# A change to a kernel

A Trainium2 kernel in raw Bass. Each change is traced through the code before it is run; then its result is given, and at the end why.

## The inputs

From the reference program:

~~~python
kernel_name = 'mk_prb_d1_jaxref_r8_83dc16'
~~~

The reference program's inputs, by name, type and shape:

~~~text
L0_attn_hidden_states: float32 [4, 1024, 256]
L0_attn_w_q: float32 [256, 256]
L0_attn_w_k: float32 [256, 256]
L0_attn_w_v: float32 [256, 256]
L0_attn_w_o: float32 [256, 256]
L0_attn_eg_w1: float32 [64, 256]
L0_attn_eg_b1: float32 [64]
L0_attn_eg_w2: float32 [1, 64]
L0_attn_eg_b2: float32 [1]
L0_attn_memory_gate: float32 [16]
L0_attn_fine_memories: float32 [4, 16, 16, 16]
L0_attn_fine_memory_norms: float32 [4, 16, 16]
L0_ffn_gate_weight: float32 [8, 256]
L0_ffn_w_gate: float32 [8, 176, 256]
L0_ffn_w_up: float32 [8, 176, 256]
L0_ffn_w_down: float32 [8, 256, 176]
L0_ffn_sw_gate: float32 [352, 256]
L0_ffn_sw_up: float32 [352, 256]
L0_ffn_sw_down: float32 [256, 352]
~~~

## The kernel

This version passes the check below. Parts that the changes do not touch are left out, as marked.

~~~python
import numpy as np
import concourse.bass as bass
from concourse import mybir
from collections import Counter
from contextlib import ExitStack
F32 = mybir.dt.float32
F32R = mybir.dt.float32r
BF16 = mybir.dt.bfloat16
I32 = mybir.dt.int32
ALU = mybir.AluOpType
ACT = mybir.ActivationFunctionType
AX = mybir.AxisListType
P = 128
B, SEQ, H = 4, 1024, 256
T = B * SEQ
NTA = T // P
NT = SEQ // P
NS = 2
ST = SEQ // NS
TS = ST // P
KC = H // P
NH, HD, NM = 16, 16, 4
# ... lines 23 to 25 left out
E, F, FS = 8, 176, 352
TOP = 2
# ... lines 28 to 31 left out
NP = NH // 2
# ... lines 33 to 39 left out
SF = (P, P, FS - 2 * P)
STEPS = ((0, 2), (1, 2), (0, 0), (0, 1), (1, 0), (1, 1))
HSLOT = {(s, f): 3 if (s, f) == (1, 2) else f for s, f in STEPS}
NBLK = TOP * T // P + E - 1
# ... lines 44 to 55 left out
    def sem(name):
        return scope.enter_context(nc.semaphore(name))
# ... lines 58 to 62 left out
def chain(eng, done, before=0):
    links = [0]
    def link(ins):
        links[0] += 1
        ins.then_inc(done, 1)
        eng.wait_ge(done, before + links[0])
    return link, links
TOKEN_LINKS = 15
REGION = T + P
SCATTERED = 16 * TOP * NT
def tokens_phase(nc, d, c, w):
    with ExitStack() as scope:
        sb, bank, sem = places(nc, scope)
# ... lines 76 to 78 left out
        x_in = [x.rearrange(by_tile, t=NT) for x in (sk_old, v_old[:, 0:NT * H])]
        xn = [x.rearrange(by_tile, t=NT) for x in (sq_old, v_old[:, NT * H:])]
        hT_size = (len(SF) + 1) * ST
        q_old, k_old = (c[n][:, :, :].rearrange("p g n -> p (g n)") for n in ("q_half", "k_half"))
        xT = [q_old[:, i * KC * SEQ:(i + 1) * KC * SEQ].rearrange("p (k n) -> p k n", k=KC) for i in range(2)]
        hT = [k_old[:, i * hT_size:(i + 1) * hT_size].rearrange("p (f n) -> p f n", f=len(SF) + 1)
              for i in range(2)]
        silu, hf = (x[:, :, :] for x in c["parts"]["q"])
        stage_d = c["parts"]["k"][0][0:FC, :, :].rearrange("p k n -> p (k n)")
        stage_w, stage_q = c["mem_rows"][:, :], sb("stage_q", [P, Q_PIECE])
        n_sg, n_su, n_sd = KC * (FS + E), KC * FS, len(SF) * H
# ... lines 90 to 94 left out
        sd = of_shared(2 * (n_sg + n_su), n_sd, len(SF))
# ... lines 96 to 99 left out
        base_sb = c["x_in"][:, :, :].rearrange("p (s t) c -> p s t c", s=NS)
        stats = sb("stats", [P, NT, 6])
        meanvar = sb("meanvar", [P, NT, 2])
        tick, tick_p, tick_s = sb("tick", [P, 1]), sb("tick_p", [P, 1]), sb("tick_s1", [P, 1])
        ln_eps, half_neg, neg = sb("ln_eps", [P, NT]), sb("half_neg", [P, NT]), sb("neg", [P, NT])
# ... lines 105 to 109 left out
        ones_bf, before_bf = sb("ones_bf", [P, P], BF16), sb("before_bf", [P, P], BF16)
# ... lines 111 to 136 left out
        ps_a = [bank(f"t_a{i}") for i in range(2)]
        ps_g = [bank(f"t_g{i}") for i in range(2)]
        ps_u = [bank(f"t_u{i}") for i in range(2)]
        ps_y = [bank(f"t_y{i}") for i in range(2)]
        s_const, s_sw, s_swh, s_swl, s_pro = (
# ... lines 142 to 147 stand in the diff
        s_xT, s_xh, s_xl = sem("t_xT"), sem("t_xh"), sem("t_xl")
        s_g, s_u, s_silu, s_gu, s_hh, s_hl, s_y, s_base = (
            sem("t_g"), sem("t_u"), sem("t_silu"), sem("t_gu"), sem("t_hh"), sem("t_hl"), sem("t_y"),
            sem("t_base"))
        s_lgT, s_lg, s_mask, s_pre, s_pos, s_slot = (
# ... lines 153 to 159 left out
        POOL_LINKS = 3
        NB = NS * len(SF)
        per_batch = [
            (s_stage, 48), (s_bst[0], 16), (s_bst[1], 16), (s_mv, 1),
            (s_rstd, 1), (s_xn, NT), (s_xT, NS * KC), (s_xh, NS * KC), (s_xl, NS * KC), (s_g, NB),
# ... lines 165 to 176 stand in the diff
        pieces = (("wb", stage_w, W_PIECE), ("wqkv", stage_q[:, :], Q_PIECE),
                  ("wd", stage_d[:, :], D_PIECE))
        x_tok = d["x_tok"].rearrange("(b t p) c -> b p t c", t=NT, p=P)
        xn_d = d["xn"].rearrange("(b t p) c -> b p t c", t=NT, p=P)
        base_d = d["base"].rearrange("(s t p) c -> s p t c", t=TS, p=P)
        block = scope.enter_context(nc.Block())
        @block.sync
        def _(sp):
            def tokens(u, index):
                sp.dma_start(x_in[u][:, :, :], x_tok[bass.ds(index, 1), :, :, :]
# ... lines 187 to 197 stand in the diff
                         ).then_inc(s_sw, 16)
            sp.dma_start(st_d[0:SF[2], 2, :], d["sd_t"][2 * P:FS, :]).then_inc(s_sw, 16)
            for it in range(B // 2):
                for u in range(2):
                    b = it * 2 + (2 + u)
                    sp.wait_ge(s_base, b * 2 * NS)
                    if b == B + 1:
                        sp.wait_ge(s_xst[0], 32)
# ... lines 206 to 208 left out
                    if b <= B:
                        tokens(1 - u, b - 1)
# ... lines 211 to 218 left out
                    sp.dma_start(xn_d[bass.ds(b - 2, 1), :, :, :].rearrange("b p t c -> p (b t) c"),
                                 xn[u][:, :, :]).then_inc(s_xst[u], 16)
                    for s in range(NS):
# ... lines 222 to 224 left out
                        sp.dma_start(base_d[bass.ds((b - 2) * NS + s, 1), :, :, :]
                                     .rearrange("s p t c -> p (s t) c"), base_sb[:, s, :, :]
                                     ).then_inc(s_bst[s], 16)
            for u in range(2):
                sp.wait_ge(s_xst[u], (B // 2 + 1) * 16)
                sp.wait_ge(s_sc[u], B // 2 * SCATTERED)
# ... lines 231 to 243 stand in the diff
                    for s in range(NS):
                        pe.wait_ge(s_xn, b * NT + (s + 1) * TS)
                        for kc in range(KC):
                            if s:
# ... lines 248 to 251 left out
                            for j in range(TS):
                                mm = pe.transpose(ps_a[kc][:, j * P:(j + 1) * P],
                                                  xn[u][:, s * TS + j, kc * P:(kc + 1) * P],
                                                  c["ident"][:, :])
                            mm.then_inc(s_xT, 1)
                    def hidden(k):
                        s, f = STEPS[k]
                        sup = slice(s * ST, (s + 1) * ST)
                        rows = SF[f] + (E if f == 2 else 0)
# ... lines 261 to 268 left out
                        rows = SF[f]
# ... lines 270 to 275 left out
                    def logits(s):
# ... lines 277 to 280 left out
                        for j in range(TS):
                            mm = pe.matmul(ps_a[s][:, j * E:(j + 1) * E],
                                           silu[SF[2]:SF[2] + E, s, j * P:(j + 1) * P],
                                           c["ident"][SF[2]:SF[2] + E, SF[2]:SF[2] + E],
                                           start=True, stop=True)
                        mm.then_inc(s_lgT, 1)
                    def down(s):
                        pe.wait_ge(s_hl, b * NB + 4 + 2 * s)
                        for j in range(TS):
                            if j % 2 == 0:
                                pe.wait_ge(s_base, b * 2 * NS + 2 * s + j // 2 - 1)
                            for f in range(len(SF)):
                                mm = three(pe, ps_y[j // 2][:, (j % 2) * H:(j % 2 + 1) * H],
                                           [hT[i][0:SF[f], HSLOT[s, f], j * P:(j + 1) * P] for i in range(2)],
                                           [sd[i][0:SF[f], f, :] for i in range(2)],
                                           f == 0, f == len(SF) - 1)
                            if j % 2:
                                mm.then_inc(s_y, 1)
                    def early_rows():
# ... lines 300 to 302 left out
                        for j in range(KC):
                            for i in range(TS):
# ... lines 305 to 307 left out
                    def early_projections():
# ... lines 309 to 317 left out
                        for t in range(TS):
                            for kc in range(KC):
                                at = kc * 3 * H + 2 * H
                                mm = three(pe, ps_a[t // 2][:, (t % 2) * H:(t % 2 + 1) * H],
                                           [a_xT[i][:, kc, t * P:(t + 1) * P] for i in range(2)],
# ... lines 323 to 328 stand in the diff
                        for i in range(NT):
                            mm = pe.matmul(ps_a[0][:, (i + 1) * E:(NT + 1) * E], ones_bf[:, :],
# ... lines 331 to 336 stand in the diff
                    hidden(2)
                    logits(1)
# ... lines 339 to 344 stand in the diff
                        early_rows()
                    down(1)
                    if b == B + 1:
# ... lines 348 to 374 stand in the diff
                                           ACT.Copy).then_inc(s_xh, 1)
                    def silu_of(k):
                        s, f = STEPS[k]
                        act.wait_ge(s_g, b * NB + k + 1)
# ... lines 379 to 381 left out
                        ins = act.activation(silu[0:SF[f], k % 2, :], ps_g[k % 2][0:SF[f], :], ACT.Silu)
                        if f == 2:
                            ins = act.activation(silu[SF[2]:SF[2] + E, s, :],
                                                 ps_g[k % 2][SF[2]:SF[2] + E, :], ACT.Copy)
                        ins.then_inc(s_silu, 1)
                    def high(k):
# ... lines 388 to 390 left out
                        act.activation(hT[0][0:SF[f], HSLOT[s, f], :], hf[0:SF[f], k % 2, :], ACT.Copy).then_inc(s_hh, 1)
                    def logits_out(s):
                        act.wait_ge(s_lgT, b * NS + s + 1)
                        act.wait_ge(s_slot, b)
# ... lines 395 to 400 stand in the diff
                    logits_out(0)
                    silu_of(2)
                    high(1)
                    logits_out(1)
# ... lines 405 to 407 left out
                    for part, st, size in pieces:
                        act.activation(w[part][0][:, bass.ds((b - 2) * size, size)], st, ACT.Copy).then_inc(s_wh, 1)
                    silu_of(4)
                    high(3)
                    high(4)
# ... lines 413 to 422 stand in the diff
            act.wait_ge(s_hl, (B + 2) * NB)
            act.wait_ge(s_tab, TO_BLOCKS)
            for i, (what, j) in enumerate(EARLY):
                ps = (ps_g + ps_u)[i]
# ... lines 427 to 432 left out
            for t in range(TS):
# ... lines 434 to 437 left out
        def _(dve):
            dve.memset(ones_bf[:, :], 1.0)
            dve.memset(mask[:, NT, :], 0.0)
            dve.memset(c["run"][:, :], 0.0)
            dve.memset(ln_eps[:, :], LN_EPS)
# ... lines 443 to 451 stand in the diff
                dve.memset(tick[:, :], 0.0)
                for t in range(NT):
# ... lines 454 to 465 stand in the diff
                dve.wait_ge(s_wl, (B + 2) * 3)
                def per_block(x):
                    return x.unsqueeze(1).broadcast_to([P, NI, E])
                table(dve.tensor_tensor(tail_f[:, :], c["run"][:, :], c["region"][:, :], ALU.add))
                dve.tensor_copy(tail_i[:, :], tail_f[:, :]).then_inc(s_tail, 1)
                table(dve.tensor_scalar(count_f[:, :], c["run"][:, :], float(P - 1), None, ALU.add))
# ... lines 472 to 479 left out
                dve.wait_ge(s_sc[0], B // 2 * SCATTERED)
                dve.wait_ge(s_xst[0], (B // 2 + 1) * 16)
# ... lines 482 to 485 left out
                table(dve.tensor_tensor(tmp[:, :, :], oh[:, :, :], per_block(first[:, 0:E]), ALU.mult))
# ... lines 487 to 491 left out
                table(dve.tensor_scalar(start[:, :], start[:, :], float(P), None, ALU.mult))
                table(dve.scalar_tensor_tensor(start[:, :], blk_e[:, :], float(REGION), start[:, :], ALU.mult, ALU.add))
# ... lines 494 to 498 left out
                for j in reversed(range(UNROLL + 1)):
                    table(dve.scalar_tensor_tensor(pack[:, :], pack[:, :], float(E), digit[j], ALU.mult, ALU.add))
                table(dve.tensor_copy(c["pack"][:, :], pack[:, :]))
                table(dve.tensor_copy(c["start"][:, :], start[:, :]))
            def early_sums():
                for i, (what, j) in enumerate(EARLY):
                    to = c[{"q": "sqT", "k": "skT"}[what]][:, j, 0:ST]
                    dve.wait_ge(p_elu, i + 1)
                    if what == "q":
                        dve.scalar_tensor_tensor(to, e_elu[:, i % 2, :], 1.0, to, ALU.min, ALU.add,
                                                 accum_out=c["qsum"][:, j, 0:1]).then_inc(p_sum, 1)
                    else:
                        dve.scalar_tensor_tensor(to, e_elu[:, i % 2, :], 1.0, to, ALU.min, ALU.add
                                                 ).then_inc(p_sum, 1)
            def token_tables():
                dve.wait_ge(s_hl, (B + 2) * NB)
                table(dve.scalar_tensor_tensor(shift_e[:, :], first[:, 0:E], float(P), c["region"][:, :],
                                              ALU.mult, ALU.subtract))
                table(dve.tensor_tensor(moved[:, :, :], c["picks"][:, :, :, :].rearrange("p k t e -> p (k t) e"),
                                       shift_e[:, :].unsqueeze(1).broadcast_to([P, TOP * NTA, E]), ALU.mult))
# ... lines 519 to 521 left out
                table(dve.tensor_scalar(moved_s[:, :], moved_s[:, :], float(2 * P), None, ALU.add))
                table(dve.tensor_copy(c["from"][:, :], moved_s[:, :]))
                dve.wait_ge(s_exp, 1)
                for k in range(TOP):
                    table(dve.tensor_tensor(exs[:, k, :, :], c["picks"][:, k, :, :], ex[:, :, :], ALU.mult))
# ... lines 527 to 529 left out
                table(dve.scalar_tensor_tensor(z[:, 3, :], z[:, 2, :], 1e-20, z[:, 3, :], ALU.mult, ALU.add))
                table(dve.reciprocal(z[:, 2, :], z[:, 3, :]))
                for k in range(TOP):
                    table(dve.tensor_tensor(c["cw"][:, k, :], z[:, k, :], z[:, 2, :], ALU.mult))
            for it in range(B // 2):
                for u in range(2):
                    b = it * 2 + (2 + u)
# ... lines 537 to 543 left out
                    def rows_of(k):
# ... lines 545 to 548 left out
                        dve.tensor_tensor(hf[0:SF[f], k % 2, :], ps_u[k % 2][0:SF[f], :],
                                          silu[0:SF[f], k % 2, :], ALU.mult).then_inc(s_gu, 1)
                    def low(k):
                        s, f = STEPS[k]
                        dve.wait_ge(s_hh, b * NB + k + 1)
                        dve.tensor_tensor(hT[1][0:SF[f], HSLOT[s, f], :], hf[0:SF[f], k % 2, :],
                                          hT[0][0:SF[f], HSLOT[s, f], :].bitcast(F32), ALU.subtract).then_inc(s_hl, 1)
                    def residual(s):
                        for j in range(2):
                            dve.wait_ge(s_y, b * 2 * NS + 2 * s + j + 1)
                            dve.wait_ge(s_bst[s], b * 16)
                            t = s * TS + 2 * j
# ... lines 561 to 566 stand in the diff
                    if b <= B:
                        norm_stats(b + 1, 1 - u, it * 16 + (32 + 16 * u))
                    rows_of(2)
                    low(1)
                    def over_experts(x):
# ... lines 572 to 580 left out
                    link(dve.tensor_tensor(r_b[:, :, :], r_b[:, :, :], by_rank, ALU.mult))
# ... lines 582 to 584 left out
                    link(dve.scalar_tensor_tensor(r_b[:, :, :], picks[0], -3e38, logit[:, :, :],
                                                  ALU.mult, ALU.add))
# ... lines 587 to 589 left out
                    link(dve.tensor_tensor(r_c[:, :, :], r_c[:, :, :], by_rank, ALU.mult))
# ... lines 591 to 605 left out
                    link(dve.tensor_tensor(pos[:, :, :], pos[:, :, :],
                                           c["region"][:, :].unsqueeze(1).broadcast_to([P, NT, E]), ALU.add))
                    dve.tensor_tensor(r_b[:, :, :], picks[0], pos[:, :, :], ALU.mult)
                    link(dve.tensor_tensor(r_c[:, :, :], picks[1], pos[:, :, :], ALU.mult))
# ... lines 610 to 612 left out
                    if it:
                        dve.wait_ge(s_sc[u], it * SCATTERED)
                    dve.tensor_copy(slot_i[u][:, :, :], slot_f[:, :, :]).then_inc(s_slot, 1)
                    for n, (part, st, size) in enumerate(pieces):
                        at = bass.ds((b - 2) * size, size)
                        dve.wait_ge(s_wh, b * 3 + n + 1)
                        dve.tensor_tensor(w[part][1][:, at], st, w[part][0][:, at].bitcast(F32),
# ... lines 620 to 637 left out
        def _(pool):
            for signal, count in per_batch:
                pool.sem_inc(signal, 2 * count)
            for signal, count in per_pass:
                pool.sem_inc(signal, count)
            pool.wait_ge(s_neg, 1)
            def scale_and_shift(b):
                link, links = chain(pool, s_pool, b * POOL_LINKS)
                pool.wait_ge(s_mv, b + 1)
                link(pool.tensor_tensor(varp[:, :], meanvar[:, :, 1], ln_eps[:, :], ALU.add))
                link(pool.tensor_tensor(rstd[:, :], varp[:, :], half_neg[:, :], ALU.pow))
# ... lines 649 to 662 stand in the diff
                    for t in range(NT):
                        for k in range(TOP):
                            pool.indirect_dma_start(
                                d["rows"], bass.IndirectOffsetOnAxis(ap=slot_i[u][:, k, t:t + 1], axis=0),
                                xn[u][:, t, :], None).then_inc(s_sc[u], 16)
                            if b <= B and k:
                                pool.wait_ge(s_sc[u], it * SCATTERED + 16 * TOP * (t + 1))
TABLE_LINKS = 0
MEMORY_AT = 4
def experts_phase(nc, d, c, w):
    with ExitStack() as scope:
        sb, bank, sem = places(nc, scope)
# ... lines 675 to 685 left out
        tick_s = sb("tick_s", [P, 1])
# ... lines 687 to 695 left out
        mem_high, mem_row = (x[:, :, :].rearrange("p k n -> p (k n)")[:, 0:NP * MV]
                             .rearrange("p (g n) -> p g n", g=NP) for x in c["parts"]["q"])
        lows = {"q": c["parts"]["q"][1][:, :, :], "k": sb("k_low", [P, KC, ST])[:, :, :]}
# ... lines 699 to 702 left out
        def _(sp):
            def fetch(j, buf):
                at = sp.value_load(c["start"][0:1, j], min_val=0, max_val=E * REGION - P)
# ... lines 706 to 710 left out
            for to, name in ((mem[:, :, 0:NM * HD], "mem"), (mem[:, :, NM * HD:NM * (HD + 1)], "mem_norms")):
                sp.dma_start(to, d[name].rearrange("p (g n) -> p g n", g=NP)).then_inc(s_mem, 16)
            sp.dma_start(c["x_in"][:, :, :], d["xn"][0:NT * P, :].rearrange("(t p) c -> p t c", p=P)
                         ).then_inc(c["s_x"], 16)
            with sp.Fori(0, SLOTS // UNROLL) as it:
                for u in range(UNROLL):
                    n = it * UNROLL + (u + 4)
# ... lines 718 to 731 left out
        def _(pe):
# ... lines 733 to 738 left out
            for m in range(KC):
                mm = pe.matmul(ps_h[1][:, 0:NM], c["before"][:, :], c["norms"][:, m, :],
# ... lines 741 to 755 left out
            with pe.Fori(0, SLOTS // UNROLL) as it:
                word = pe.value_load(c["pack"][0:1, bass.ds(it, 1)], min_val=0, max_val=E ** (UNROLL + 2) - 1)
# ... lines 758 to 761 left out
                for u in range(UNROLL):
                    n = it * UNROLL + (u + 4)
# ... lines 764 to 774 left out
                    pe.wait_ge(s_ga[(u + 2) % UNROLL], it * 16 + (16 if u < 2 else 32))
# ... lines 776 to 786 left out
        def _(act):
# ... lines 788 to 790 left out
            act.activation(tick_s[:, :], c["lane"][:, :], ACT.Silu)
# ... lines 792 to 794 left out
            def blocks(it):
                for u in range(UNROLL):
                    n = it * UNROLL + (u + 4)
                    q, o = u % 2, (u - 1) % 2
                    act.wait_ge(s_up, n + 1)
                    act.activation(silu[q][:, :], ps_up[q][:, 0:F], ACT.Silu).then_inc(s_silu, 1)
# ... lines 801 to 806 left out
            for it in range(MEMORY_AT):
                blocks(it)
                if it == 0:
                    for what in ("q", "k"):
                        act.activation(c["parts"][what][0][:, :, :].bitcast(F32R),
# ... lines 812 to 814 left out
            with act.Fori(MEMORY_AT, SLOTS // UNROLL) as it:
                blocks(it)
        @block.vector
        def _(dve):
            link, _ = chain(dve, s_tab)
            dve.memset(c["before"][:, :], 1.0).then_inc(s_ones, 1)
            for q in range(2):
                link(dve.memset(h_sb[q][:, :], 0.0))
            for i in range(2):
                ins = (dve.tensor_scalar(hb[0][i][:, :, :], c["ident"][0:FC, :].unsqueeze(1).broadcast_to([FC, 2, P]),
                                       0.0, None, ALU.mult))
# ... lines 826 to 835 left out
            def result(n, q, stored):
                dve.wait_ge(s_dn, n - 1)
                dve.wait_ge(s_yst[q], stored)
                dve.tensor_copy(y_sb[q][:, :], ps_y[q][:, 0:H]).then_inc(s_y, 1)
            with dve.Fori(0, SLOTS // UNROLL) as it:
                for u in range(UNROLL):
                    n = it * UNROLL + (u + 4)
# ... lines 843 to 845 left out
                    dve.tensor_tensor(h_sb[q][:, :], ps_up[q][:, F:2 * F], silu[q][:, :],
                                      ALU.mult).then_inc(s_h, 1)
# ... lines 848 to 850 left out
                    result(n, q, it * 32 + 16 + (16 if u >= 2 else 0))
# ... lines 852 to 856 left out
        def _(pool):
# ... lines 858 to 866 left out
            for n, what in enumerate(("q", "k")):
                pool.wait_ge(s_high, n + 1)
                both = [c["parts"][what][0][:, :, :], lows[what]]
                link(pool.tensor_tensor(both[1], sums[what][:, :, 0:ST], both[0], ALU.subtract))
                for g in range(PP):
                    for r in range(2):
                        for slot, i in enumerate((0, 1, 0) if what == "q" else (0, 0, 1)):
# ... lines 874 to 888 left out
            pool.tensor_tensor(coarse_m, coarse_m, c["alive"][:, NM:NM + 1].unsqueeze(2).broadcast_to([P, NP, HD]),
                               ALU.mult).then_inc(s_mdone, 1)
# ... lines 891 to 895 left out
            for r in range(2):
                to = [(of_fine[:, :, n, r, :], slice(n * HD, (n + 1) * HD)) for n in range(NM)]
                to += [(mem_rows[:, :, CF + r * HD:CF + (r + 1) * HD], slice(NM * (HD + 1), MV - 1)),
                       (of_norms[:, :, 0:NM, r], slice(NM * HD, NM * (HD + 1))),
                       (of_norms[:, :, NM:NM + 1, r], slice(MV - 1, MV))]
                for out, z in to:
                    link(pool.tensor_tensor(out, mem_high[:, :, z],
                                            c["hi_of"][:, r:r + 1].unsqueeze(2).broadcast_to([P, NP, z.stop - z.start]),
                                            ALU.mult))
                link(pool.tensor_tensor(mem_row, mem[:, :, :],
                                        c["lo_of"][:, r:r + 1].unsqueeze(2).broadcast_to([P, NP, MV]), ALU.mult))
                for out, z in to:
                    link(pool.tensor_tensor(out, out, mem_row[:, :, z], ALU.add))
def attention_order():
    order = [("xT", 1, 1, 0), ("xT", 1, 1, 1)] + [("norms", 1, 0, j) for j in range(NB3)]
    order += [("q", 1, 1, 0), ("q", 1, 1, 1)]
    tiles = [(b, t) for b in range(1, B + 1) for t in range(NT)]
    for i, (b, t) in enumerate(tiles):
# ... lines 914 to 926 left out
        if i:
            order.append(("fine", *tiles[i - 1], 0))
        order += [("coarseT", b, t, 0), ("scores", b, t, 2), ("scores", b, t, 3)]
        if i:
            order.append(("fine", *tiles[i - 1], 1))
# ... lines 932 to 934 left out
        if i > 1:
            order.append(("oproj", *tiles[i - 2], 0))
        if i + 1 < len(tiles):
            order += [("norms", *tiles[i + 1], j) for j in range(NB3)]
# ... lines 939 to 949 left out
        if i:
            order.append(("outT", *tiles[i - 1], 0))
# ... lines 952 to 959 left out
TURN = {use: n for n, use in enumerate(RING)}
def attention_phase(nc, d, c, w):
    with ExitStack() as scope:
        sb, bank_, sem = places(nc, scope)
        x_in = c["x_in"]
# ... lines 965 to 967 left out
        parts = {"q": c["parts"]["q"], "k": c["parts"]["k"] + [sb("k_part1", [P, KC, ST])]}
# ... lines 969 to 972 left out
        ones = c["before"]
        st = {what: [c[f"{what}_half"][:, :, :], sb(f"{what}_st1", [P, NP, ST], F32R)[:, :, :]]
              for what in ("q", "k")}
        part_of = {what: [x[:, :, :].bitcast(F32R) for x in parts[what]] for what in ("q", "k")}
# ... lines 977 to 1001 left out
        s_gexp, s_pro, s_pdve = sem("a_gexp"), sem("a_pro"), sem("a_pdve")
# ... lines 1003 to 1005 left out
        s_x = c["s_x"]
# ... lines 1007 to 1014 left out
        s_ph, s_pl, s_st = ({what: sem(f"a_{n}_{what}") for what in ("q", "k")} for n in ("ph", "pl", "st"))
# ... lines 1016 to 1023 left out
        a_batch = [
            (s_x, 16), (s_tick, NT), (s_qtot, 1), (s_yc, NT),
# ... lines 1026 to 1038 left out
        first_half = [(s_xh, KC), (s_xl, KC), (s_v, TS), (s_elu, 2 * KC), (s_elu_used, 2 * KC), (s_sq, KC), (s_sk, KC)]
        first_half += [(ready[n], KC) for n in ("xT", "q", "k")] + [(ready["v"], TS)]
# ... lines 1041 to 1049 left out
        elu_turn = {x: i for i, x in enumerate(elus)}
# ... lines 1051 to 1071 left out
        out_v = d["out"].rearrange("(b s t p) c -> b s p t c", s=NS, t=TS, p=P)
        block = scope.enter_context(nc.Block())
        @block.sync
        def _(sp):
            def fetch(b):
                sp.dma_start(x_in[:, :, :], x_src[b - 1:b, :, :, :].rearrange("b p t c -> p (b t) c")
                             ).then_inc(s_x, 16)
            def half(s):
                return slice(s * TS, (s + 1) * TS)
# ... lines 1081 to 1083 left out
            def store(b, s):
                since(sp, s_sum, b * NT + (s + 1) * TS)
                sp.dma_start(out_v[b - 1, s, :, :, :], total[:, half(s), :]).then_inc(s_out[s], 16)
            def stack(what, b, s):
                since(sp, s_pl[what], b * NS + s + 1)
                since(sp, ready["scores"], (b - 1) * 4 * NT + (s + 1) * 4 * TS)
                for g in range(PP):
                    for r in range(2):
                        for slot, i in enumerate((0, 1, 0) if what == "q" else (0, 0, 1)):
                            sp.dma_start(st[what][s][64 * r + HD * slot:64 * r + HD * (slot + 1), g:NP:PP, :]
                                         .bitcast(F32),
                                         parts[what][i][(2 * g + r) * HD:(2 * g + r + 1) * HD, :, :]
# ... lines 1096 to 1117 left out
        def _(pe):
            def walk(items):
                for item in items:
                    what, b, n, j = item
                    if item == ("norms", 1, 0, 0):
                        since(pe, s_pro, 1)
# ... lines 1124 to 1126 left out
                    tok, col = slice(t * P, (t + 1) * P), slice(t % TS * P, (t % TS + 1) * P)
# ... lines 1128 to 1130 left out
                    if what == "xT":
                        since(pe, s_x, bb * 16 + 16)
                        for i in range(TS):
                            mm = pe.transpose(ps[:, i * P:(i + 1) * P],
                                              x_in[:, n * TS + i, j * P:(j + 1) * P], c["ident"][:, :])
# ... lines 1136 to 1142 left out
                    elif what == "v":
                        since(pe, s_xl, bb * NS * KC + (t // TS + 1) * KC)
                        for kc in range(KC):
                            at = kc * 3 * H + 2 * H
                            mm = three(pe, ps[:, 0:H], [xT[i][:, kc, (t % TS) * P:(t % TS + 1) * P] for i in range(2)],
# ... lines 1148 to 1153 left out
                    elif what == "norms":
                        since(pe, s_st["q"], b * NS * STACKED + (t // TS + 1) * STACKED)
                        for i, g in enumerate(range(j * BP, min((j + 1) * BP, NP))):
                            mm = pe.matmul(ps[:, i * WN:(i + 1) * WN], st["q"][t // TS][:, g, col],
                                           mem_st[:, g, :],
                                           start=True, stop=True)
                    elif what == "keys":
                        since(pe, s_sk, b * NS * KC + (t // TS + 1) * KC)
                        for m in range(KC):
                            mm = pe.transpose(ps[:, m * P:(m + 1) * P], skT[:, m, tok], c["ident"][:, :])
                    elif what == "scores":
                        since(pe, s_st["k"], b * NS * STACKED + (t // TS + 1) * STACKED)
                        two = [ps, use_bank(pe, (what, b, n, j + 1))]
                        for i in range(PP):
                            g = (j // 2) * PP + i
                            for r in range(2):
                                rows = slice(64 * r, 64 * r + 3 * HD)
                                mm = pe.matmul(two[r][:, i * P:(i + 1) * P], st["k"][t // TS][rows, g, col],
                                               st["q"][t // TS][rows, g, col], start=True, stop=True)
# ... lines 1173 to 1228 left out
        def _(act):
            act.activation(mem_st[:, :, :], c["mem_rows"][:, 0:NP * WN].rearrange("p (g w) -> p g w", g=NP),
                           ACT.Copy).then_inc(s_pro, 1)
            act.activation(keep[:, :], c["gate"][:, :], ACT.Exp, scale=-1.0).then_inc(s_gexp, 1)
            def walk(items):
                for item in items:
# ... lines 1235 to 1253 left out
                    if what == "xT":
                        since(act, ready["v"], bb * NT + n * TS)
# ... lines 1256 to 1302 left out
        def _(dve):
            link, links = chain(dve, s_pdve)
            link(dve.tensor_scalar(half_b2[:, :], c["b2"][:, :], 0.5, None, ALU.mult))
# ... lines 1306 to 1308 left out
            link(dve.tensor_scalar(keep[:, :], gate[:, :], -1.0, 1.0, ALU.mult, ALU.add))
            link(dve.tensor_scalar(keep[:, :], keep[:, :], 1e-30, None, ALU.max))
            link(dve.reciprocal(over_keep[:, :], keep[:, :]))
            link(dve.tensor_scalar(half_gate[:, :], gate[:, :], 0.5, None, ALU.mult))
            for m in range(KC):
                for i in range(NM):
                    dve.tensor_tensor(norm_bd[:, m, :, i, :],
                                      c["same_head"][:, :].rearrange("p (g r) -> p g r", r=2),
                                      c["norms"][:, m, i:i + 1].unsqueeze(2).broadcast_to([P, PP, 2]), ALU.mult)
            def walk(items):
                link, _ = chain(dve, s_dve)
                for item in items:
# ... lines 1321 to 1324 left out
                    if what == "split":
                        name = "qk"[j]
                        since(dve, s_ph[name], bb * NS + n + 1)
                        dve.tensor_tensor(part_of[name][1],
                                          {"q": sqT, "k": skT}[name][:, :, n * ST:(n + 1) * ST],
                                          parts[name][0][:, :, :], ALU.subtract
# ... lines 1331 to 1338 left out
                    elif what in ("q", "k"):
# ... lines 1340 to 1352 left out
                        if (what, n, j) == ("q", NS - 1, KC - 1):
                            dve.tensor_tensor(qtot[:, :], qsum[:, :, 0], qsum[:, :, 1], ALU.add).then_inc(s_qtot, 1)
                            since(dve, s_qtot, bb + 1)
                            for m in range(KC):
                                ins = dve.tensor_scalar(qmean[:, m, :], ones[:, :], qtot[:, m:m + 1], 1.0 / SEQ,
                                                        ALU.mult, ALU.mult)
# ... lines 1359 to 1381 left out
                    elif what == "norms":
# ... lines 1383 to 1391 left out
                        dve.tensor_tensor(coarse[:, :].rearrange("p (g r e) -> p g r e", r=2, e=HD),
                                          both[:, :, CF:CC].rearrange("p g (r e) -> p g r e", e=HD),
                                          rn[:, :, NM, :].unsqueeze(3).broadcast_to([P, NP, 2, HD]),
                                          ALU.mult).then_inc(s_coarse, 1)
                    elif what == "scores":
                        since(dve, ready["scores"], b * 4 * NT + 4 * t + j + 1)
                        since(dve, ready["values"], b * NT + t)
                        dve.tensor_tensor(probs[:, j, :, :], ps[:, :].rearrange("p (h i) -> p h i", i=P),
                                          c["causal"][:, :].unsqueeze(1).broadcast_to([P, 4, P]),
                                          ALU.mult).then_inc(s_probs, 1)
                    elif what == "local":
# ... lines 1403 to 1407 left out
                        dve.tensor_tensor(local[:, :].rearrange("p (h e) -> p h e", e=HD), heads[:, :, 0:HD],
                                          den[:, :].unsqueeze(2).broadcast_to([P, NH, HD]),
                                          ALU.mult).then_inc(s_local, 1)
# ... lines 1411 to 1425 left out
                    elif what == "fold":
                        since(dve, ready["state"], b * (NT - 1) + t + 1)
                        since(dve, ready["local"], b * NT + t + 1)
                        dve.tensor_tensor(state[:, :, :].rearrange("p k (h e) -> p k h e", e=HE),
                                          sums[:, 0:KC * HH * HE].rearrange("p (k h e) -> p k h e", k=KC, e=HE),
                                          c["same_head"][:, :].unsqueeze(1).unsqueeze(3)
                                          .broadcast_to([P, KC, HH, HE]), ALU.mult).then_inc(s_state, 1)
                    elif what == "fine":
# ... lines 1434 to 1436 left out
                        dve.tensor_tensor(prod[:, half, :, :].rearrange("p g n (r e) -> p g (n r) e", e=HD),
                                          with_mem[t % 2][:, half, 0:CF].rearrange("p g (m e) -> p g m e", e=HD),
                                          coef[:, half, :, :].rearrange("p g n r -> p g (n r)").unsqueeze(3)
                                          .broadcast_to([P, PP, NM * 2, HD]), ALU.mult).then_inc(s_prod, 1)
# ... lines 1441 to 1446 left out
        def _(pool):
            for r in range(2):
                pool.memset(st["q"][1][64 * r + 2 * HD:64 * (r + 1), :, :].bitcast(F32), 0.0).then_inc(s_zero, 1)
                pool.wait_ge(s_zero, r + 1)
            def walk(items):
# ... lines 1452 to 1454 left out
                    pool.tensor_tensor(tick_a[:, :], c["lane"][:, :], c["lane"][:, :],
                                       ALU.add).then_inc(s_tick, 1)
# ... lines 1457 to 1463 left out
                for what, b, t, j in items:
                    if what == "outT":
                        pool.wait_ge(s_bx[t // TS], b * 16)
# ... lines 1467 to 1484 left out
def build(nc, d):
    d["rows"] = nc.dram_tensor("d_rows", (E * REGION, H), F32, kind="Internal").ap()
    with ExitStack() as scope:
        sb, _, sem = places(nc, scope)
# ... lines 1489 to 1493 left out
        loads = []
# ... lines 1495 to 1499 left out
        c["loads"], c["n_load"], c["s_load"] = loads, len(loads), sem("c_load")
        c["from"], c["cw"] = sb("from_row", [P, TOP, NTA], I32), sb("cw", [P, TOP, NTA])
        c["x_in"], c["s_x"] = sb("xn_in", [P, NT, H]), sem("a_x")
# ... lines 1503 to 1505 left out
        c["parts"] = {what: [sb(f"{what}_part{i}", [P, KC, ST]) for i in range(n)] for what, n in (("q", 2), ("k", 1))}
# ... lines 1507 to 1574 left out
~~~

## The check

Each version is built for the chip and then run in the instruction-level simulator with its race detector on. The run must end, and the outputs must be finite and agree with the reference within bounds. A version can fail by a data race, a semaphore race, a deadlock, NaN or inf, wrong values, a read of memory that it has not written, or a refusal by the build. The simulator fills memory that was never written with NaN and refuses most reads of bytes that still belong to an earlier tile. The race detector takes semaphore waits and drains, with what follows from them, as order. Queue order serves between TensorE's matmuls and transposes, except in the row-tile case below; on another engine it does not order a compute instruction's write after an earlier compute instruction's read, whatever the distance. It also counts as data races, when nothing orders them, two engines on one PSUM bank and 32-partition quadrant, reads included; two matmuls from different row tiles of one tiling mode into one bank and quadrant; and two Pool instructions in which different Q7 cores both read or both write the same 16 partitions, the cores being counted from each operand's start partition. A wait on an engine's compute instruction covers its earlier compute instructions. Most reads of SBUF or PSUM bytes last written under another tensor's name are refused, padding included.

## Change 1, to the kernel above

~~~diff
--- before.py
+++ after.py
@@ -142,6 +142,7 @@
             sem("t_const"), sem("t_sw"), sem("t_swh"), sem("t_swl"), sem("t_pro"))
         s_stage, s_tick, s_tail, s_tailed, s_neg = (
             sem("t_stage"), sem("t_tick"), sem("t_tail"), sem("t_tailed"), sem("t_neg"))
+        s_ident, s_first = sem("t_ident"), [sem(f"t_first{h}") for h in range(NS)]
         s_x, s_xst, s_sc = ([sem(f"t_{n}{u}") for u in range(2)] for n in ("x", "xst", "sc"))
         s_bst = [sem(f"t_bst{s}") for s in range(NS)]
         s_st, s_mv, s_rstd, s_xn = sem("t_st"), sem("t_mv"), sem("t_rstd"), sem("t_xn")
@@ -165,12 +166,12 @@
             (s_u, NB), (s_silu, NB), (s_gu, NB), (s_hh, NB), (s_hl, NB), (s_y, 2 * NS), (s_base, 2 * NS),
             (s_lgT, NS), (s_lg, NS), (s_mask, 1), (s_pre, 1), (s_pos, 1), (s_slot, 1), (s_wh, 3),
             (s_wl, 3), (s_st, 1), (s_tick, 1), (s_dve, TOKEN_LINKS), (s_pool, POOL_LINKS)]
-        per_pass = [(s[u], n) for s, n in ((s_x, 16), (s_xst, 16)) for u in range(2)]
+        per_pass = [(s_x[0], 32), (s_x[1], 16), (s_xst[0], 16), (s_xst[1], 16)]
         flat = [xn[u][:, :, :].rearrange("p t n -> p (t n)") for u in range(2)]
         n_g, n_u = KC * (FS + E), KC * FS
-        st_g = flat[0][:, 0:n_g].rearrange("p (k n) -> p k n", k=KC)
-        st_u = flat[0][:, n_g:n_g + n_u].rearrange("p (k n) -> p k n", k=KC)
-        st_d = flat[1][:, 0:len(SF) * H].rearrange("p (f n) -> p f n", f=len(SF))
+        st_g = flat[1][:, 0:n_g].rearrange("p (k n) -> p k n", k=KC)
+        st_u = flat[1][:, n_g:n_g + n_u].rearrange("p (k n) -> p k n", k=KC)
+        st_d = base_sb[:, 0, 0:len(SF), :]
         shared = [(st_g, [t[:, :, :] for t in sg]), (st_u, [t[:, :, :] for t in su]),
                   (st_d[:, 0:2, :], [t[:, 0:2, :] for t in sd]),
                   (st_d[0:SF[2], 2, :], [t[0:SF[2], 2, :] for t in sd])]
@@ -187,11 +188,13 @@
                              .rearrange("b p t c -> p (b t) c")).then_inc(s_x[u], 16)
             def tails():
                 sp.wait_ge(s_tail, 1)
+                sp.wait_ge(c["s_load"], (c["n_load"] - 1) * 16)
                 for e in range(E):
                     at = sp.value_load(tail_i[0:1, e:e + 1], min_val=0, max_val=E * REGION - P)
                     sp.dma_start(d["rows"][bass.ds(at, P), :], filler).then_inc(s_tailed, 16)
-            sp.wait_ge(s_x[0], 16)
-            tokens(0, 0)
+            for h in range(NS):
+                sp.dma_start(x_in[0][:, h * TS:(h + 1) * TS, :], x_tok[0, :, h * TS:(h + 1) * TS, :]
+                             ).then_inc(s_first[h], 16)
             sp.dma_start(st_g, d["sg_t"].rearrange("(k p) n -> p k n", p=P)).then_inc(s_sw, 16)
             sp.dma_start(st_u, d["su_t"].rearrange("(k p) n -> p k n", p=P)).then_inc(s_sw, 16)
             sp.dma_start(st_d[:, 0:2, :], d["sd_t"][0:2 * P, :].rearrange("(f p) n -> p f n", p=P)
@@ -231,13 +234,10 @@
             sp.wait_ge(s_tailed, 16 * E)
             for s in range(NS):
                 sp.wait_ge(s_bst[s], (B + 2) * 16)
-            sp.wait_ge(c["s_load"], c["n_load"] * 16)
+            sp.wait_ge(c["s_load"], (c["n_load"] - 1) * 16)
         @block.tensor
         def _(pe):
-            pe.wait_ge(s_pro, 1)
-            pe.wait_ge(s_swl, len(shared))
-            pe.wait_ge(s_swh, len(shared))
-            pe.wait_ge(c["s_load"], c["n_load"] * 16)
+            pe.wait_ge(s_ident, 16)
             for it in range(B // 2):
                 for u in range(2):
                     b = it * 2 + (2 + u)
@@ -323,6 +323,8 @@
                                            [w["wqkv"][i][:, at:at + H] for i in range(2)], kc == 0, kc == KC - 1)
                             mm.then_inc(p_v, 1)
                     def ranks():
+                        if b == 2:
+                            pe.wait_ge(s_pro, 1)
                         pe.wait_ge(s_mask, b + 1)
                         pe.matmul(ps_a[0][:, 0:(NT + 1) * E], before_bf[:, :],
                                   mask[:, :, :], start=True, stop=False)
@@ -331,6 +333,8 @@
                                            mask[:, i, :].unsqueeze(1).broadcast_to([P, NT - i, E]),
                                            start=False, stop=(i == NT - 1))
                         mm.then_inc(s_pre, 1)
+                    if b == 2:
+                        pe.wait_ge(s_swl, 2)
                     hidden(0)
                     hidden(1)
                     logits(0)
@@ -339,6 +343,8 @@
                     hidden(3)
                     hidden(4)
                     ranks()
+                    if b == 2:
+                        pe.wait_ge(s_swl, len(shared))
                     down(0)
                     hidden(5)
                     if b == B + 1:
@@ -348,27 +354,29 @@
                         early_projections()
         @block.scalar
         def _(act):
-            for to, source in c["loads"]:
+            act.dma_start(*c["loads"][0]).then_inc(s_ident, 16)
+            for to, source in c["loads"][1:]:
                 act.dma_start(to, source).then_inc(c["s_load"], 16)
-            act.wait_ge(s_sw, 64)
-            act.wait_ge(c["s_load"], c["n_load"] * 16)
-            for st, parts in shared:
+            def shared_high(n):
+                st, parts = shared[n]
                 act.activation(parts[0], st, ACT.Copy).then_inc(s_swh, 1)
-            act.wait_ge(s_swl, len(shared))
-            def normed(b, u, stored, scattered=0):
-                act.wait_ge(s_rstd, b + 1)
-                act.wait_ge(s_xst[u], stored)
-                if scattered:
-                    act.wait_ge(s_sc[u], scattered)
-                for t in range(NT):
+            def normed(b, u, tiles):
+                for t in tiles:
                     act.activation(xn[u][:, t, :], x_in[u][:, t, :], ACT.Identity,
                                    bias=shift[:, t:t + 1], scale=rstd[:, t:t + 1]).then_inc(s_xn, 1)
-            act.activation(tick_s[:, :], c["lane"][:, :], ACT.Silu)
-            normed(2, 0, 16)
+            act.wait_ge(s_neg, 1)
+            act.activation(tick_s[:, :], neg[:, 0:1], ACT.Silu)
+            act.wait_ge(s_rstd, 3)
+            normed(2, 0, range(TS))
+            act.wait_ge(s_sw, 64)
+            shared_high(0)
+            shared_high(1)
             for it in range(B // 2):
                 for u in range(2):
                     b = it * 2 + (2 + u)
                     for s in range(NS):
+                        if b == 2 and s:
+                            normed(2, 0, range(TS, NT))
                         for kc in range(KC):
                             act.wait_ge(s_xT, b * NS * KC + s * KC + kc + 1)
                             act.activation(xT[0][:, kc, s * ST:(s + 1) * ST], ps_a[kc][:, :],
@@ -395,6 +403,9 @@
                         act.activation(logit[:, s * TS:(s + 1) * TS, :],
                                        ps_a[s][:, 0:TS * E].rearrange("p (t e) -> p t e", e=E),
                                        ACT.Copy).then_inc(s_lg, 1)
+                    if b == 2:
+                        shared_high(2)
+                        shared_high(3)
                     silu_of(0)
                     silu_of(1)
                     high(0)
@@ -413,10 +424,17 @@
                     silu_of(5)
                     high(5)
                     if b <= B:
-                        normed(b + 1, 1 - u, (it + 1 + u) * 16, (it + u) * SCATTERED)
+                        act.wait_ge(s_rstd, b + 2)
+                        act.wait_ge(s_xst[1 - u], (it + 1 + u) * 16)
+                        if it + u:
+                            act.wait_ge(s_sc[1 - u], (it + u) * SCATTERED)
+                        else:
+                            act.wait_ge(s_swl, len(shared))
+                        normed(b + 1, 1 - u, range(NT))
             for j in range(KC):
                 act.wait_ge(p_xT, j + 1)
                 act.activation(a_xT[0][:, j, :], ps_a[j][:, :], ACT.Copy).then_inc(p_xh, 1)
+            act.wait_ge(c["s_load"], (c["n_load"] - 1) * 16)
             act.wait_ge(s_slot, B + 2)
             act.wait_ge(s_wl, (B + 2) * 3)
             act.activation(ex[:, :, :], c["dist"][:, :, :], ACT.Exp).then_inc(s_exp, 1)
@@ -443,9 +461,12 @@
             dve.memset(neg[:, :], -1.0)
             dve.memset(half_neg[:, :], -0.5).then_inc(s_neg, 1)
             def norm_stats(b, u, loaded):
-                dve.wait_ge(s_x[u], loaded)
+                if b > 2:
+                    dve.wait_ge(s_x[u], loaded)
                 dve.wait_ge(s_xn, b * NT)
                 for t in range(NT):
+                    if b == 2 and t % TS == 0:
+                        dve.wait_ge(s_first[t // TS], 16)
                     ins = dve.bn_stats(stats[:, t, :], x_in[u][:, t, :])
                 ins.then_inc(s_st, 1)
                 dve.wait_ge(s_st, b + 1)
@@ -454,12 +475,16 @@
                     ins = dve.bn_aggr(meanvar[:, t, :], stats[:, t, :])
                 ins.then_inc(s_mv, 1)
             norm_stats(2, 0, 32)
-            dve.wait_ge(c["s_load"], c["n_load"] * 16)
-            dve.tensor_scalar(c["region"][:, :], c["region"][:, :], float(REGION) / T, None, ALU.mult)
-            dve.tensor_copy(before_bf[:, :], c["before"][:, :]).then_inc(s_pro, 1)
-            for n, (st, parts) in enumerate(shared):
+            def shared_low(n):
+                st, parts = shared[n]
                 dve.wait_ge(s_swh, n + 1)
                 dve.tensor_tensor(parts[1], st, parts[0].bitcast(F32), ALU.subtract).then_inc(s_swl, 1)
+            shared_low(0)
+            shared_low(1)
+            def constants():
+                dve.wait_ge(c["s_load"], (c["n_load"] - 1) * 16)
+                dve.tensor_scalar(c["region"][:, :], c["region"][:, :], float(REGION) / T, None, ALU.mult)
+                dve.tensor_copy(before_bf[:, :], c["before"][:, :]).then_inc(s_pro, 1)
             table, tables = chain(dve, s_tab)
             def block_tables():
                 dve.wait_ge(s_slot, B + 2)
@@ -561,6 +586,10 @@
                             dve.tensor_tensor(base_sb[:, s, 2 * j:2 * j + 2, :],
                                               ps_y[j][:, :].rearrange("p (t n) -> p t n", n=H),
                                               x_in[u][:, t:t + 2, :], ALU.add).then_inc(s_base, 1)
+                    if b == 2:
+                        shared_low(2)
+                        shared_low(3)
+                        constants()
                     rows_of(0)
                     rows_of(1)
                     low(0)
@@ -649,14 +678,14 @@
                 link(pool.tensor_tensor(shift[:, :], meanvar[:, :, 0], neg[:, :], ALU.mult))
                 pool.tensor_tensor(shift[:, :], shift[:, :], rstd[:, :], ALU.mult).then_inc(s_rstd, 1)
             scale_and_shift(2)
-            pool.wait_ge(c["s_load"], c["n_load"] * 16)
+            pool.wait_ge(c["s_load"], (c["n_load"] - 1) * 16)
             for it in range(B // 2):
                 for u in range(2):
                     b = it * 2 + (2 + u)
                     if b <= B:
                         scale_and_shift(b + 1)
                     pool.wait_ge(s_slot, b + 1)
-                    pool.wait_ge(c["s_load"], c["n_load"] * 16)
+                    pool.wait_ge(c["s_load"], (c["n_load"] - 1) * 16)
                     pool.wait_ge(s_tick, b)
                     pool.tensor_tensor(tick_p[:, :], c["lane"][:, :], c["lane"][:, :],
                                        ALU.add).then_inc(s_tick, 1)
~~~

### Trace

1. Hunks in order.
- New semaphores `s_ident`, `s_first[0..1]`.
- `per_pass`: `s_x[0]` is seeded 32, `s_x[1]` 16, `s_xst` 16 each.
- `st_g`, `st_u` move from `flat[0]` (`xn[0]`) to `flat[1]` (`xn[1]`, in `v_old`); `st_d` moves to `base_sb[:, 0, 0:3, :]` (in `c["x_in"]`).
- Sync: `tails` gains a load wait; `tokens(0, 0)` becomes two half loads on `s_first`; the closing wait uses `n_load - 1`.
- PE: the start waits shrink to `s_ident`; at b=2 come waits on `s_swl` 2, `s_pro` and `s_swl` 4.
- ACT: `loads[0]` goes to `s_ident`; splits become `shared_high(n)`; `normed` is split over tiles for b=2; `s_load` wait moves to before `dist`.
- DVE: `norm_stats(2)` waits on `s_first`; `shared_low` 0, 1 stay early, 2, 3 and `constants` go inside b=2.
- Pool: two load waits use `n_load - 1`.

2. Token counts. Before, `s_x[0]` held 16 seed + 16 from `tokens(0, 0)` = 32; now 32 comes from the seed. At b=2, `norm_stats(3, 1, 32)` needs `s_x[1]` = 16 + 16 from `tokens(1, 1)`. At b=3, `norm_stats(4, 0, 48)` needs 32 + 16. At b=4, `norm_stats(5, 1, 48)` needs 16 + 2*16. Can the value be reached with one load missing? Each wait equals the full total of seed and loads so far, so no subset meets it, and `norm_stats(2, 0, 32)` has no `s_x` wait at all.

3. First load. `x_tok[0, :, h*TS:(h+1)*TS, :]` is [128, 4, 256], like `x_in[0][:, h*TS:(h+1)*TS, :]`. DVE waits `s_first[0]` at t=0 and `s_first[1]` at t=4. Each semaphore has one DMA in flight, and the Trainium skill's DMA page says only the full 16 means landed; both waits ask for 16. ACT reads the same bytes after `s_rstd` 3 (seed 2 + 1), which follows `s_mv` 3, which follows `s_st` 3 after all eight `bn_stats`. Both halves are covered.

4. Does `xn[0]` still hold staging when `normed(2, 0, range(TS))` writes it? No DMA now targets `flat[0]`. The dropped `s_xst[0]` wait was for 16, the seed itself, so it protected no store. The next writer, `normed(4, 0, ...)` at b=3, waits `s_xst[0]` 32 and `s_sc[0]` at `SCATTERED`, since it + u = 1.

5. `xn[1]` staging. n_g = 2*(352+8) = 720, n_u = 704, end 1424 of 2048 elements. `x_in[1]` is `v_old[:, 0:NT*H]` and `xn[1]` is `v_old[:, NT*H:]`, so `tokens(1, 1)` does not hit it. Its readers are ACT `shared_high(0/1)` and DVE `shared_low(0/1)`. The overwriter is `normed(3, 1, range(NT))` at the end of b=2. There it + u = 0, so the `else` gives `act.wait_ge(s_swl, len(shared))`. DVE's last increment covers its earlier reads, and DVE had waited `s_swh`, which covers ACT's reads.

6. `base_sb` staging. The view is [128, 3, 256], the shape `sd` had before; the fourth DMA fills only 96 rows of slot 2, and `shared[3]` reads just those. The overwriter is `residual(0)` on DVE at b=2, while the readers include `shared_low(2/3)` on DVE, where queue order does not protect a write after a read. `residual` waits `s_y` 9; PE raises it from `down(0)`, which follows `pe.wait_ge(s_swl, len(shared))`. So DVE reads → `s_swl` 4 → PE → `s_y` → write. `sp` stores the buffer only after `s_base`.

7. Split weights on PE. Two DVE increments give `s_swl` 2, after sg[1] and su[1]; sg[0] and su[0] follow through `s_swh` 1 and 2. `hidden(0)` comes after that wait. `down(0)` needs `sd` and comes after 4. `logits` uses `silu` and `ident`, not the shared weights.

8. Deadlock at b=2? ACT: four `normed` tiles (`s_xn` 16 → 20), `s_sw` 64, `shared_high(0/1)`, copies for s=0, four more tiles (24), copies for s=1, `shared_high(2/3)`, `silu_of(0)`. PE: s=0 needs `s_xn` 20, s=1 needs 24; both counts come before ACT's copies of the same half. DVE: stats, `shared_low(0/1)` on `s_swh` 1, 2, the b=2 head, `shared_low(2/3)` on 3, 4, `constants`, `rows_of(0)`. PE's `s_swl` 2 is met by DVE before its loop. None of ACT's work up to `shared_high(3)` needs DVE beyond its opening memsets, stats and the xT parts; lines 248 to 251 and 537 to 543 are left out, but the printed order has each producer ahead of its consumer.

9. Rewriting `shift` and `rstd`. Second-half `normed(2)` now runs late. Could `scale_and_shift(3)` overwrite them first? It waits `s_mv` 4, which DVE gives after `norm_stats(3)` waited `s_xn` 24, all eight tiles. `meanvar` is rewritten after that same wait. No hole.

10. Constants. `ranks` at b=2 reads `before_bf` after `s_pro` 1; `ones_bf` was set earlier on DVE, so the same wait covers it. `c["region"]` is scaled in `constants` and read in the `pos` add after linked waits on later DVE instructions, which cover it. DVE needs `s_load`, whose DMAs ACT issued first, so `ranks` gets its signal. ACT's `c["dist"]` read follows its new wait. Pool's `c["lane"]` read follows its wait.

11. Was `c["lane"]` the ACT warm-up input? It is now `neg[:, 0:1]`, behind `s_neg` 1; the increment sits on the `half_neg` memset, which follows the `neg` memset on DVE. Shape [128, 1] to [128, 1] in SBUF is legal. `s_neg` is raised once.

12. `s_load` totals. ACT sends `loads[1:]` to it, hence (n_load - 1)*16, a full total. All printed waits are changed. Does `loads[0]` hold `ident`? Lines 1489 to 1493 and 1495 to 1499 are left out; the name says so but no printed line proves it. Likewise, any unprinted wait for `n_load * 16` would hang; none is printed. PE waits `s_ident` before its first transpose, and `logits` reads `ident` on the same engine.

13. Reuse of `x_in[0]`. `tokens(0, 2)` at b=3 waits `s_base` 12, i.e. all four residual adds of batch 2. These follow `s_y`, hence PE's transposes of all eight `xn[0]` tiles, hence ACT's reads of `x_in[0]`. The late half of `normed` is covered as well.

14. Weighing. No fault follows from the printed lines. The riskiest new access is `residual(0)` writing `base_sb` over `st_d`, closed by `pe.wait_ge(s_swl, len(shared))` ahead of `down(0)`; next is `normed(3, 1)` over `st_g`, closed by the `else` wait. What remains open is the unseen order of `loads` and any unseen wait on the old count. The forecast is that the version passes.

Verdict before the run: it passes the check (chance of passing: 86 in 100).

### Result

The version passed the check. It also gave the right result on a Trainium2 chip.

## Why change 1 passed

A near version failed with a semaphore race:

~~~text
SemaphoreRace: DVE (I-1486) waits for semaphore $113 t_first >= 16, which can be met by SP (I-52) (incremented it to 16) and also by SP (I-53) (incremented it to 32): on hardware the wait may pass after either.
~~~

From that version to this one:

~~~diff
--- before.py
+++ after.py
@@ -143,5 +143,5 @@
         s_stage, s_tick, s_tail, s_tailed, s_neg = (
             sem("t_stage"), sem("t_tick"), sem("t_tail"), sem("t_tailed"), sem("t_neg"))
-        s_ident, s_first = sem("t_ident"), sem("t_first")
+        s_ident, s_first = sem("t_ident"), [sem(f"t_first{h}") for h in range(NS)]
         s_x, s_xst, s_sc = ([sem(f"t_{n}{u}") for u in range(2)] for n in ("x", "xst", "sc"))
         s_bst = [sem(f"t_bst{s}") for s in range(NS)]
@@ -195,5 +195,5 @@
             for h in range(NS):
                 sp.dma_start(x_in[0][:, h * TS:(h + 1) * TS, :], x_tok[0, :, h * TS:(h + 1) * TS, :]
-                             ).then_inc(s_first, 16)
+                             ).then_inc(s_first[h], 16)
             sp.dma_start(st_g, d["sg_t"].rearrange("(k p) n -> p k n", p=P)).then_inc(s_sw, 16)
             sp.dma_start(st_u, d["su_t"].rearrange("(k p) n -> p k n", p=P)).then_inc(s_sw, 16)
@@ -467,5 +467,5 @@
                 for t in range(NT):
                     if b == 2 and t % TS == 0:
-                        dve.wait_ge(s_first, 16 * (t // TS + 1))
+                        dve.wait_ge(s_first[t // TS], 16)
                     ins = dve.bn_stats(stats[:, t, :], x_in[u][:, t, :])
                 ins.then_inc(s_st, 1)
~~~

The place that could most easily break is the first load. `x_in[0]` now arrives as two half DMAs, issued back to back with no wait between them, and `norm_stats(2, 0, 32)` reads half 0 before it waits for half 1. The lines that keep this right are `.then_inc(s_first[h], 16)` and `dve.wait_ge(s_first[t // TS], 16)`: each semaphore has one DMA, so 16 can mean only that half.

In the near version both halves raised one `s_first`, and the wait at t = 0 was for 16. The message says that wait can be met by SP (I-52) and also by SP (I-53); `bn_stats` could then read half 0 before it landed. The wait for 32 at t = 4 was the full total and came too late for tiles 0 to 3. The deciding rule is in the message and in the Trainium skill's DMA page: completion is not in issue order, and two DMAs in flight that share a semaphore can fill each other's count.

The moved staging is also ordered. `normed(3, 1, ...)` overwrites `st_g` and `st_u` after `act.wait_ge(s_swl, len(shared))`. `residual(0)` overwrites `st_d` after `s_y` 9, which PE raises behind its own `s_swl` wait for 4.

The trace in hindsight. The forecast was right. Step 3 decided the case: "Each semaphore has one DMA in flight", with both waits at the full 16. Steps 5 and 6 close the reuse of `xn[1]` and `base_sb`. The recounted values hold: 1424 of 2048 elements, `s_xn` 16 to 20 to 24, `s_y` 9, `s_x` waits 32, 48 and 48.

Step 12 left two doubts on lines not printed: whether `loads[0]` is `ident`, and whether an unseen wait still asks for `n_load * 16`. Step 8 also rested in part on left-out lines. The pass settles that no such wait hangs the run and that the load order served the transposes.

To carry over. When one load is split into several DMAs with no order between their completions so that a consumer can start on the first part, check that each partial wait names a semaphore that only that part's DMA raises; on a shared one, only the full total is safe.
